# A change to a kernel

A Trainium2 kernel in raw Bass. Each change is traced through the code before it is run; then its result is given, and at the end why.

## The inputs

From the reference program:

~~~python
kernel_name = 'mk_xattn_ffn_d1_seqx_r4_d366f7'
~~~

The reference program's inputs, by name, type and shape:

~~~text
x: float32 [2, 1024, 256]
ctx_1024: float32 [2, 77, 256]
L0_xattn_ln_m_g: float32 [256]
L0_xattn_ln_m_b: float32 [256]
L0_xattn_ln_l_g: float32 [256]
L0_xattn_ln_l_b: float32 [256]
L0_xattn_Wq: float32 [256, 1024]
L0_xattn_Wkv: float32 [256, 2048]
L0_xattn_Wout: float32 [1024, 256]
L0_ffn_group_centroids: float32 [8, 256]
L0_ffn_expert_centroids: float32 [32, 256]
L0_ffn_bias: float32 [32]
L0_ffn_wg: float32 [32, 256, 512]
L0_ffn_wu: float32 [32, 256, 512]
L0_ffn_wd: float32 [32, 512, 256]
L0_ffn_sg: float32 [256, 512]
L0_ffn_su: float32 [256, 512]
L0_ffn_sd: float32 [512, 256]
~~~

## The kernel

This version passes the check below. Parts that the changes do not touch are left out, as marked.

~~~python
from contextlib import ExitStack
import concourse.bass as bass
from concourse import mybir
F32 = mybir.dt.float32
F32R = mybir.dt.float32r
I32 = mybir.dt.int32
U32 = mybir.dt.uint32
ALU = mybir.AluOpType
ACT = mybir.ActivationFunctionType
AX = mybir.AxisListType
P = 128
class Chain:
    def __init__(self, eng, sem):
        self.eng, self.sem, self.n = eng, sem, 0
    def done(self, ins):
        self.n += 1
        ins.then_inc(self.sem, 1)
    def wait(self):
        self.eng.wait_ge(self.sem, self.n)
QUADS = 4
KEY_TILES = 9
TURNS = 8
TURNS_B = TURNS // 2
GROUPS = 4
GT = 4
LAST_D = QUADS - 1
LAST_T = TURNS - 1
FILLS = 5
SCATTERS = GT * 4
WPIECES = 3
HIDS = 4
NCHUNKS = 4
KEY_PIECES = 3
def turn_slots():
    slots = []
    for d in range(QUADS):
        n, ahead = (d + 1) % QUADS, -int(d == LAST_D)
        prev, behind = (d - 1) % QUADS, int(d == 0)
        pp = n // 2
        project = n % 2 == 0
        def nxt(*ev):
            return ev, ahead
        def own(*ev):
            return ev, 0
        def old(*ev):
            return ev, behind
        def values(make, block, kts):
            return [make("av", block, kt) for kt in kts]
        def project_q():
            return [nxt("q", pp, n % 2), nxt("hi", "q", pp, n % 2, (0, 1))]
        def project_k(i):
            return [nxt("k", pp, i), nxt("hi", "k", pp, i, (0, 1))]
        q_again, q_low = nxt("hi", "q", pp, n % 2, (2, 3)), nxt("lo", "q", pp, n % 2)
        k_low = [nxt("lo", "k", pp, i) for i in range(3)]
        first_values = values(own, d, (0, 1, 2))
        more_values = values(own, d, (3, 4, 5))
        last_values = values(old, prev, (6, 7, 8))
        own_max = [own("max", d, 1, i) for i in range(4)]
        next_max = [nxt("max", n, 0, i) for i in range(4)]
        out = [old("out", prev, i) for i in range(2)]
        after = {(0, 8): [own("row", d, 1), old("sum", prev)],
                 (1, 1): [],
                 (1, 2): [old("norm", prev), next_max[0]],
                 (1, 3): first_values + [next_max[1]],
                 (1, 4): [out[0], next_max[2]],
                 (0, 7): last_values[2:]}
        if project:
            after[0, 0] = [own_max[0]] + project_k(0) + [own_max[1], k_low[0]]
            after[0, 2] = project_k(2) + [own_max[2], k_low[2]]
            after[0, 3] = project_k(1) + [k_low[1]]
            after[0, 5] = project_q() + [q_again] + last_values[:2] + [q_low, own_max[3]]
            after[1, 5] = [nxt("v", pp, 0), next_max[3]]
            after[1, 6] = more_values + [nxt("row", n, 0), out[1]]
            after[1, 7] = [nxt("v", pp, 1)]
            after[1, 8] = [nxt("v", pp, 2)]
        else:
            after[0, 0] = [own_max[0]] + project_q()
            after[0, 1] = [own_max[1]]
            after[0, 2] = [q_again]
            after[0, 3] = [own_max[2], q_low]
            after[0, 4] = last_values[:2]
            after[0, 5] = [own_max[3]]
            after[1, 6] = [out[1], next_max[3]]
            after[1, 7] = more_values + [nxt("row", n, 0)]
        if d == 0:
            after[1, 1] = [own("w", 1)] + after[1, 1]
        if d == 2:
            after[1, 1] = [(("w", 0), -1)] + after[1, 1]
        for h in range(2):
            for kt in range(KEY_TILES):
                slots.append([own("st", d, h, kt)] + ([own("add", d, h, kt)] if kt else []) + after.get((h, kt), []))
    return slots
def extra_events():
    extra = {}
    def put(block, h, kt, place, *events):
        extra.setdefault((block // QUADS, block % QUADS, h, kt), []).extend((place, ev) for ev in events)
    def a(block, *events):
        put(block, 1, 3, "mid", *events)
    def b(block, *events):
        put(block, 1, 7 - block % 2, "row", *events)
    def c(block, *events):
        put(block, 0, 5, "end", *events)
    def d(block, *events):
        put(block, 1, 8, "end", *events)
    def ring(block, *events):
        put(block, 1, 0, "end", *events)
    def ring_early(block, *events):
        put(block, 0, 3, "end", *events)
    for j in range(FILLS):
        put(1 + j, 0, 6, "end", ("fill", j))
    a(0, ("cenn",))
    for i in range(4):
        a(6 + 2 * i, ("zs", i))
        ring(7 + 2 * i, ("zt", i))
        a(7 + 2 * i, ("ze", i))
        d(7 + 2 * i, ("zl", i))
    a(16, ("stat_a", 0))
    b(16, ("stat_b", 0))
    a(17, ("stat_a", 1))
    b(17, ("stat_b", 1))
    put(17, 1, 7, "end", ("root", 0), ("root", 1))
    a(18, ("norm_a", 0))
    b(18, ("norm_b", 0))
    d(18, ("norm_c", 0))
    ring(19, ("turned", 0, 0))
    a(19, ("low", 0, 0))
    b(19, ("norm_a", 1))
    d(19, ("norm_b", 1))
    ring_early(20, ("turned", 0, 1))
    c(20, ("low", 0, 1))
    ring(20, ("score", 0))
    a(20, ("scored", 0), ("top", 0))
    b(20, ("mask_a", 0))
    d(20, ("mask_b", 0))
    a(21, ("best_a", 0))
    b(21, ("best_b", 0))
    d(21, ("norm_c", 1))
    put(22, 0, 4, "end", ("gexp", 0))
    c(22, ("hot_a", 0))
    a(22, ("hot_b", 0))
    b(22, ("hot_c", 0))
    d(22, ("gates", 0))
    ring(23, ("pos", 0))
    a(23, ("places_a", 0))
    b(23, ("places_b", 0))
    ring_early(24, ("turned", 1, 0))
    c(24, ("low", 1, 0))
    ring(24, ("turned", 1, 1))
    a(24, ("low", 1, 1))
    ring(25, ("score", 1))
    a(25, ("scored", 1), ("top", 1))
    b(25, ("mask_a", 1))
    d(25, ("mask_b", 1))
    c(26, ("best_a", 1))
    a(26, ("best_b", 1), ("hot_a", 1))
    b(26, ("hot_b", 1))
    d(26, ("hot_c", 1))
    put(26, 1, 4, "end", ("gexp", 1))
    ring(27, ("pos", 1))
    a(27, ("places_a", 1))
    b(27, ("gates", 1))
    d(27, ("places_b", 1))
    spots = [(0, 2), (0, 7), (1, 2), (1, 7)]
    for i in range(SCATTERS):
        put(24 + i // 4, *spots[i % 4], "end", ("scat", 0, i))
        put(28 + i // 4, *spots[i % 4], "end", ("scat", 1, i))
    put(30, 0, 6, "end", ("wload", 0))
    put(30, 1, 3, "end", ("ws", 0))
    d(30, ("wl", 0))
    put(31, 0, 0, "end", ("wload", 1))
    put(31, 0, 5, "end", ("ws", 1))
    put(31, 1, 1, "end", ("wl", 1))
    put(31, 1, 5, "end", ("stat_a", 2))
    put(31, 1, 6, "end", ("stat_b", 2), ("wload", 2))
    put(31, 1, 8, "end", ("root", 2))
    return extra
def whole_plan():
    before = [("w", 0), ("kv", 0), ("zn",), ("k", 0, 0), ("hi", "k", 0, 0, (0, 1)), ("q", 0, 0), ("kv", 1),
              ("lo", "k", 0, 0), ("hi", "q", 0, 0, (0, 1)), ("hi", "q", 0, 0, (2, 3)), ("zc",), ("k", 0, 2),
              ("lo", "q", 0, 0), ("hi", "k", 0, 2, (0, 1)), ("k", 0, 1), ("lo", "k", 0, 2), ("bstat", 0),
              ("hi", "k", 0, 1, (0, 1)), ("bstat", 1), ("lo", "k", 0, 1), ("max", 0, 0, 0), ("v", 0, 0),
              ("max", 0, 0, 1), ("v", 0, 1), ("max", 0, 0, 2), ("v", 0, 2), ("max", 0, 0, 3), ("row", 0, 0)]
    plan = [(ev, 0) for ev in before]
    slots, extra = turn_slots(), extra_events()
    ahead = [ev for slot in slots for ev, back in slot if back == -1]
    assert set(ahead) <= set(before), set(ahead) - set(before)
    for T in range(TURNS):
        for slot in slots:
            more = extra.get((T,) + slot[0][0][1:], [])
            for n, (ev, back) in enumerate(slot):
                place = "row" if ev[0] == "row" else "mid" if n == len(slot) - 1 else None
                plan += [(new, T) for at, new in more if at == place]
                late = (ev, T - back) == (("out", LAST_D - 1, 1), LAST_T)
                if 0 <= T - back < TURNS and not late:
                    plan.append((ev, T - back))
                    if (ev, T - back) == (("out", LAST_D - 1, 0), LAST_T):
                        plan.append((("out", LAST_D - 1, 1), LAST_T))
                elif T == 0 and ev[0] == "out":
                    plan.append((("cen", ev[2]), 0))
            plan += [(new, T) for at, new in more if at == "end"]
    end = [ev for slot in slots for ev, back in slot if back == 1]
    assert [ev[0] for ev in end] == ["av"] * 3 + ["sum", "norm", "out", "out"]
    scats = [[("scat", g, i) for i in range(SCATTERS)] for g in range(GROUPS)]
    av, total, norm, outs = end[:3], end[3], end[4], end[5:]
    def hidden(c, ht):
        return [("up", c, ht), ("silu", c, ht)] + ([("high", c, ht - 1)] if ht else []) + \
               [("hid", c, ht)] + ([("lowh", c, ht - 1)] if ht else [])
    def last(c):
        return [("high", c, HIDS - 1), ("lowh", c, HIDS - 1)] + \
               ([("up", c + 1, 0), ("silu", c + 1, 0), ("hid", c + 1, 0)] if c < NCHUNKS - 1 else []) + \
               [("down", c), ("accout", c)]
    tail = av + [("up", 0, 0), ("norm_a", 2), ("norm_b", 2), total, ("silu", 0, 0), ("hid", 0, 0), ("up", 0, 1),
                 ("turned", 2, 0), ("turned", 2, 1), norm, ("silu", 0, 1), ("low", 2, 0), ("low", 2, 1), ("norm_c", 2),
                 ("hid", 0, 1), ("up", 0, 2), ("score", 2)] + outs
    tail += [("silu", 0, 2), ("high", 0, 0), ("lowh", 0, 0), ("scored", 2), ("hid", 0, 2), ("ws", 2), ("wl", 2),
             ("stat_a", 3), ("stat_b", 3), ("up", 0, 3), ("root", 3), ("high", 0, 1), ("lowh", 0, 1), ("top", 2),
             ("silu", 0, 3), ("high", 0, 2), ("lowh", 0, 2), ("hid", 0, 3), ("mask_a", 2), ("mask_b", 2),
             ("high", 0, 3), ("lowh", 0, 3), ("best_a", 2), ("best_b", 2), ("up", 1, 0), ("down", 0), ("accout", 0),
             ("norm_a", 3), ("norm_b", 3), ("silu", 1, 0), ("hid", 1, 0), ("turned", 3, 0), ("turned", 3, 1),
             ("hot_a", 2), ("up", 1, 1), ("hot_b", 2), ("hot_c", 2), ("low", 3, 0), ("low", 3, 1), ("gexp", 2),
             ("norm_c", 3), ("silu", 1, 1), ("high", 1, 0), ("hid", 1, 1), ("lowh", 1, 0), ("score", 3), ("pos", 2),
             ("up", 1, 2), ("gates", 2), ("places_a", 2), ("places_b", 2)] + scats[2]
    tail += [("silu", 1, 2), ("high", 1, 1), ("hid", 1, 2), ("lowh", 1, 1), ("up", 1, 3), ("scored", 3), ("top", 3),
             ("silu", 1, 3), ("high", 1, 2), ("hid", 1, 3), ("lowh", 1, 2), ("mask_a", 3), ("mask_b", 3),
             ("best_a", 3), ("best_b", 3)] + last(1) + [("hot_a", 3), ("hot_b", 3), ("hot_c", 3), ("gexp", 3)]
    tail += hidden(2, 1) + [("pos", 3), ("gates", 3), ("places_a", 3), ("places_b", 3)] + scats[3]
    tail += hidden(2, 2) + hidden(2, 3) + last(2)
    for ht in range(HIDS):
        tail += (hidden(3, ht) if ht else []) + ([("ws1", ht)] if ht < WPIECES else [])
    tail += last(3)[:-1] + [("feed",), ("erow", 0), ("erow", 1)] + last(3)[-1:]
    return plan + [(ev, LAST_T) for ev in tail]
ROUTE_KINDS = ("turned", "score", "pos")
JOB_KINDS = ("k", "q", "v", "row", "sum", "out", "cen", "zt", "erow") + ROUTE_KINDS
def xattn_moe(nc, x, ctx_in, ln_m_g, ln_m_b, ln_l_g, ln_l_b, Wq, Wkv, Wout, group_c, expert_c, e_bias,
              wg, wu, wd, sg, su, sd, out):
    B, S, D = x.shape
    CT = ctx_in.shape[1]
    INNER = Wq.shape[1]
    DH = 64
    H = INNER // DH
    HP = H // 2
    DT = D // P
    QT_N = S // P
    NT = B * QT_N
    NTOK = B * S
    KEYS = S + CT
    KT_N = QT_N + 1
    G, E = group_c.shape[0], expert_c.shape[0]
    TOPG, TOPK = G // 2, 4
    PER_G = E // G
    HID = wg.shape[2]
    HT = HID // P
    CAP = max(1, int(NTOK / E * TOPK * 1.25))
    CAP_TILES = [(c, min(P, CAP - c)) for c in range(0, CAP, P)]
    CTL = len(CAP_TILES)
    SLOTS = E * CAP
    RW = D + 16
    TOK, GATES, IDS = D, D + 1, D + 1 + TOPK
    EPS = 1e-5
    GE = G + E
    FP = 64
    FJ = CAP // FP
    GTOK = GT * P
    PLAN = whole_plan()
    SCORES = [ev for ev, T in PLAN if ev[0] == "st" and T == 0]
    JOB, HI_N = {}, {}
    ROUTE_RING = 1 << 20
    jobs, route_jobs = 0, 0
    for ev, T in PLAN:
        if ev[0] in ROUTE_KINDS and ev[1] >= GROUPS // 2:
            JOB[ev, T] = ROUTE_RING + route_jobs
            route_jobs += 1
        elif ev[0] in JOB_KINDS:
            JOB[ev, T] = jobs
            jobs += 1
        if ev[0] == "down":
            for i in range(4):
                JOB["y", ev[1], i] = jobs
                jobs += 1
        if ev[0] == "hi" and ev[4][-1] == (1 if ev[1] == "k" else 3):
            HI_N[ev[1:4], T] = len(HI_N) + 1
    TURNED_IN = [T for ev, T in PLAN if ev[0] == "turned" and ev[2] == DT - 1]
    J_EXPERT = JOB[("erow", 0), LAST_T]
    assert J_EXPERT % 2 == 0 and jobs == J_EXPERT + DT
    assert DT == 2 and KT_N == KEY_TILES and TOPG == TOPK and B == 2 and TURNS == HP and HT == HIDS
    assert FJ == FILLS and FJ * FP == CAP and NT == GROUPS * GT
    NCHUNK = NTOK // 512
    O_T = QUADS
    MAX_T = O_T * 8
    PIECE = -(-(KEYS - 1) // KEY_PIECES) // 2 * 2
    PIECE_W = KEYS - (KEY_PIECES - 1) * PIECE
    assert PIECE_W >= PIECE and PIECE_W % 2 == 1 and PIECE_W < 512
    ST_T = O_T * 2 * KT_N
    ADD_T = O_T * 2 * (KT_N - 1)
    xslots = nc.dram_tensor("x_slots", [SLOTS + NTOK * TOPK, RW], F32, kind="Internal").ap()
    acc = nc.dram_tensor("acc_rows", [NTOK + CAP, D], F32, kind="Internal").ap()
    acc_halves = acc.rearrange("t (h d) -> (t h) d", h=2)
    assert CAP_TILES[-1][1] * 2 == P and D == 2 * P
    with ExitStack() as stack:
        def sb(name, shape, dt=F32):
            return stack.enter_context(nc.sbuf_tensor(name, shape, dt))
        def sem(name):
            return stack.enter_context(nc.semaphore(name))
        x_sb = sb("x_sb", [P, NT, D])
        spare = sb("spare", [P, 2 * 512])
        ctx_sb = spare[0:CT, 0:B * D].rearrange("p (t d) -> p t d", t=B)
        kvT = sb("kvT", [P, DT, B * KEYS])
        wout_sb = sb("wout_sb", [P, HP, D])
        ident4 = sb("ident4", [P, 4, P], F32R)
        mask4 = sb("mask4", [P, 4, P])
        W = DT * HID
        R_KV = 2 * DT * B * KEYS
        R_PAIR = 4 * (KEYS + 1)
        R_REST = 2 * R_PAIR + 4 * S + 2 * DT * 2 * P + 2 * P
        arena_r = sb("arena_r", [P, R_KV + R_REST], F32R)
        R_VALS = 2 * KT_N * 512
        arena = sb("arena", [P, R_VALS + 2 * KT_N * P + DT * 3 * P + 6 * 512])
        def carver(mem, start=0):
            at = [start]
            def carve(words, pattern=None, **dims):
                at[0] += words
                part = mem[:, at[0] - words:at[0]]
                return part.rearrange(pattern, **dims) if pattern else part
            return carve
        carve = carver(arena_r)
        kvT_hi, kvT_lo = (carve(DT * B * KEYS, "p (k n) -> p k n", k=DT) for _ in range(2))
        k1, k2 = [], []
        for _ in range(2):
            k1.append([carve(KEYS + 1) for _ in range(2)])
            k2.append([carve(KEYS + 1) for _ in range(2)])
        q1, q2 = ([carve(S) for _ in range(2)] for _ in range(2))
        w_hi, w_lo = (carve(DT * 2 * P, "p (k c n) -> p k c n", k=DT, c=2) for _ in range(2))
        neg = [carve(P) for _ in range(2)]
        carve = carver(arena)
        probsT = carve(2 * KT_N * 512, "p (a k n) -> p a k n", a=2, k=KT_N)
        vals = carve(2 * KT_N * P, "p (b k n) -> p b k n", b=2, k=KT_N)
        w_hp = carve(DT * 3 * P, "p (k c n) -> p k c n", k=DT, c=3)
        oT, rinv = (carve(512) for _ in range(2))
        R_SUM = R_VALS + 2 * KT_N * P + DT * 3 * P + 2 * 512
        rowsum = carve(4 * 512, "p (a h n) -> p a h n", a=2, h=2)
        z_sb = arena[:, 6144:6144 + QT_N * D].rearrange("p (t d) -> p t d", t=QT_N)
        zc_sb = arena[0:CT, 0:B * D].rearrange("p (t d) -> p t d", t=B)
        at_pair = [R_KV, R_KV + R_PAIR]
        over_kv = [i * B * KEYS for i in range(2 * DT)]
        at_hi = [[at_pair[0], at_pair[0] + W, at_pair[1]], [at_pair[1] + 2 * W, over_kv[0], over_kv[1]]]
        at_lo = [[at_pair[0] + 2 * W, at_pair[0] + 3 * W, at_pair[1] + W], [at_pair[1] + 3 * W, over_kv[2], over_kv[3]]]
        assert 4 * W <= R_PAIR and W <= S
        ws_hi, ws_lo = ([[arena_r[:, lo:lo + W] for lo in slot] for slot in at] for at in (at_hi, at_lo))
        carve = carver(arena_r, R_KV + 2 * R_PAIR)
        hid_hi, hid_lo = (carve(HT * 512, "p (k n) -> p k n", k=HT) for _ in range(2))
        xe_hi, xe_lo = (carve(DT * CAP, "p (k n) -> p k n", k=DT) for _ in range(2))
        assert 2 * HT * 512 == 4 * S and 2 * DT * CAP <= 2 * DT * 2 * P + 2 * P
        carve = carver(arena)
        w_raw = [carve(3 * W) for _ in range(2)]
        xg, y_sb = ([carve(CTL * n, "p (c n) -> p c n", c=CTL) for _ in range(2)] for n in (RW, D))
        silu = [carve(512) for _ in range(2)]
        assert 6 * W + 2 * CTL * (RW + D) + 2 * 512 <= R_VALS + KT_N * P
        shared_raw = [arena[:, R_VALS:R_VALS + W]]
        at_hid = [R_VALS + 2 * KT_N * P, R_VALS + KT_N * P, R_VALS + KT_N * P + 512, R_SUM]
        hid32 = [arena[:, lo:lo + 512] for lo in at_hid]
        hT_hi, hT_lo = kvT_hi[:, :, 0:NTOK], kvT_lo[:, :, 0:NTOK]
        def gate_up(pieces, i):
            return pieces[i].rearrange("p (k n) -> p k n", k=DT)
        def down_of(piece):
            return piece.rearrange("p (k n) -> p k n", k=HT)
        h_row = [kvT[:, g % 2, g // 2 * KEYS:g // 2 * KEYS + GT * RW].rearrange("p (t d) -> p t d", t=GT)
                 for g in range(GROUPS)]
        hT = [(kvT[:, 0, 0:DT * GTOK] if g == GROUPS - 1 else spare[:, 0:DT * GTOK])
              .rearrange("p (k n) -> p k n", k=DT) for g in range(GROUPS)]
        onehot, picked = ([hT[g][:, i, :].rearrange("p (t k e) -> p t k e", t=GT, k=TOPK) for g in range(GROUPS)]
                          for i in range(2))
        assert GT * RW <= KEYS and DT * GTOK <= KEYS and GTOK == GT * TOPK * E
        def h_tile(t):
            return h_row[t // GT][:, t % GT, 0:D]
        route = sb("route", [P, GT * (GE + 3 * E + G)])
        carve = carver(route)
        sc = carve(GT * GE, "p (t g) -> p t g", t=GT)
        masked, chosen, before = (carve(GT * E, "p (t e) -> p t e", t=GT) for _ in range(3))
        gmask = carve(GT * G, "p (t g) -> p t g", t=GT)
        fill = route[0:FP, 0:2 * RW].rearrange("p (j d) -> p j d", j=2)
        z_two = route[:, 0:2 * D].rearrange("p (t d) -> p t d", t=2)
        ident = sb("ident", [P, P])
        lower = sb("lower", [P, P])
        ones = sb("ones", [P, P])
        gb = sb("gb", [P, 4, DT])
        eps = sb("eps", [P, 1])
        bias_bc = sb("bias_bc", [P, E])
        cen = spare[0:GE, B * D:B * D + D]
        cstat = sb("cstat", [GE, 4])
        cT = sb("cT", [P, DT, GE])
        stats = sb("stats", [P, QT_N, 6])
        mv = sb("mv", [P, NT + B, 2])
        cstats = sb("cstats", [CT, B, 6])
        std = sb("std", [P, NT + B])
        rstd = sb("rstd", [P, NT + B])
        ssq = sb("ssq", [P, NT])
        rnorm = sb("rnorm", [P, NT])
        sq_junk = spare[0:GE, B * D + D:B * D + 2 * D]
        pos_of = sb("pos_of", [P, GT, TOPK])
        carries = sb("carries", [P, E])
        top8 = sb("top8", [P, NT, 8])
# ... lines 402 to 405 left out
        dropslot = sb("dropslot", [P, NT, TOPK])
        slot = sb("slot", [P, NT, TOPK], I32)
        ids = sb("ids", [P, 2, CTL], I32)
        slot_gate = sb("slot_gate", [P, 2, CTL])
# ... lines 410 to 414 left out
        ROWK = [slice(0, DH), slice(DH, P)]
        OTHER = [slice(DH, P), slice(0, DH)]
        MROW = [slice(DH, DH + 4), slice(0, 4)]
        K2ROWS = [DH + 4, P]
        ps_m = stack.enter_context(nc.psum_tensor("ps_m", [P, 3, 512], F32))
        ps_st = stack.enter_context(nc.psum_tensor("ps_st", [P, 2, 512], F32))
        ps_o = stack.enter_context(nc.psum_tensor("ps_o", [P, 512], F32))
        ps_t = [stack.enter_context(nc.psum_tensor(f"ps_t{i}", [P, 512], F32)) for i in range(2)]
# ... lines 423 to 427 left out
        small_in, wout_in, w_in = (sem(n) for n in ("small_in", "wout_in", "w_in"))
# ... lines 429 to 451 left out
        o_ready, o_free, o_normed = (sem(n) for n in ("o_ready", "o_free", "o_normed"))
# ... lines 453 to 458 left out
        def last_on_bank(jobs):
            return {jn % 2: jn for jn in sorted(jobs)}.values()
        def exp_of(T, d, h, kt):
            return T * ST_T + SCORES.index(("st", d, h, kt)) + 1 + 2
        def add_of(T, d, h, kt):
            return T * ADD_T + (d * 2 + h) * (KT_N - 1) + kt
        def bank_of(j):
            return route_bank[j % 2] if j >= ROUTE_RING else ps_t[j % 2][:, :]
        def free_of(j):
            return (route_free if j >= ROUTE_RING else job_free)[j % 2]
        def ready_of(j):
            return (route_ready if j >= ROUTE_RING else job_ready)[j % 2]
        def bank_free(eng, j, more=0):
            eng.wait_ge(free_of(j), j % ROUTE_RING // 2 + 1 + more)
        def job_done(eng, j, more=0):
            eng.wait_ge(free_of(j), j % ROUTE_RING // 2 + 2 + more)
        def job_filled(eng, j, more=0):
            eng.wait_ge(ready_of(j), j % ROUTE_RING // 2 + 1 + more)
        def pair_of(T, pp):
            return 2 * (T % TURNS_B) + pp
        block = stack.enter_context(nc.Block())
        @block.sync
        def _(sp):
# ... lines 482 to 491 left out
            def load_pair(hp):
                for i, (w, col) in enumerate(((Wq, 0), (Wkv, 0), (Wkv, INNER))):
                    sp.dma_start(w_hp[:, :, i, :],
                                 w[:, hp * P + col:(hp + 1) * P + col].rearrange("(k p) n -> p k n", p=P))\
                      .then_inc(w_in, 16)
# ... lines 497 to 499 left out
            spare_rows = xslots[0:SLOTS, :].rearrange("(e j p) d -> j p e d", e=E, p=FP)
            def load_weights(slot, *parts):
                for i, w in enumerate(parts):
                    sp.dma_start(w_raw[slot][:, i * W:(i + 1) * W].rearrange("p (k n) -> p k n", n=w.shape[-1]),
                                 w).then_inc(ew_in[slot], 16)
            def load_down(slot, w):
                sp.dma_start(down_of(w_raw[slot][:, 2 * W:3 * W]), w).then_inc(down_in[slot], 16)
            def of_expert(w, e):
                return w[bass.ds(e, 1)].rearrange("o (k p) n -> p (o k) n", p=P)
            def rows_of(par, e):
                sp.dma_start(xg[par][:, 0:CTL - 1, :],
                             xslots[bass.ds(e * CAP, (CTL - 1) * P), :].rearrange("(c p) d -> p c d", p=P))\
                  .then_inc(rows_in[par], 16)
                lo, rows = CAP_TILES[-1]
                sp.dma_start(xg[par][0:rows, CTL - 1, :], xslots[bass.ds(e * CAP + lo, rows), :])\
                  .then_inc(rows_in[par], 16)
                sp.dma_start(xg[par][rows:P, CTL - 1, D:RW], xslots[bass.ds(e * CAP + lo, rows), D:RW])\
                  .then_inc(rows_in[par], 16)
            for n, (ev, T) in enumerate(PLAN):
                if ev[0] == "k" and ev[2] == 1 and (T or ev[1]):
                    pp = ev[1]
                    sp.wait_ge(pair_hi, max(HI_N[("k", pp, i), T] for i in range(3)))
                    for h in range(2):
                        sp.dma_start(k2[pp][h][ROWK[h], 0:KEYS].bitcast(F32), k1[pp][h][ROWK[h], 0:KEYS].bitcast(F32))\
                            .then_inc(copies_in[pp], 16)
                if ev[0] == "v" and ev[2] == 2 and 2 * T + ev[1] + 1 < 2 * TURNS:
                    job_filled(sp, JOB[ev, T])
                    nxt = 2 * T + ev[1] + 1
                    load_pair(pair_of(nxt // 2, nxt % 2))
                if ev[0] == "fill":
                    j = ev[1]
# ... lines 531 to 534 left out
                if ev == ("wload", 0):
                    sp.wait_ge(o_ready, LAST_T * O_T + 2)
                    sp.dma_start(gate_up(shared_raw, 0), sg.rearrange("(k p) n -> p k n", p=P)).then_inc(ew_in[0], 16)
                if ev == ("wload", 1):
                    sp.wait_ge(w_lo_done, 1)
                    sp.dma_start(gate_up(shared_raw, 0), su.rearrange("(k p) n -> p k n", p=P)).then_inc(ew_in[0], 16)
                if ev == ("wload", 2):
                    sp.wait_ge(o_ready, TURNS * O_T)
                    sp.wait_ge(added, add_of(LAST_T, LAST_D, 0, 5))
                    load_down(0, sd.rearrange("(k p) n -> p k n", p=P))
                if ev[0] == "sum" and n > PLAN.index((("wload", 2), LAST_T)):
                    job_filled(sp, JOB[ev, T])
                    sp.wait_ge(added, add_of(LAST_T, LAST_D, 1, KT_N - 1))
                    load_weights(1, *(of_expert(w, 0) for w in (wg, wu)))
                    load_down(1, of_expert(wd, 0))
# ... lines 550 to 558 left out
            def feed(par, turn, weights):
                e = turn * 2 + par
                if weights:
                    sp.wait_ge(w_lo_done, turn * (2 * WPIECES) + par * WPIECES)
                    load_weights((par + 1) % 2, *(of_expert(w, e) for w in (wg, wu)))
                sp.wait_ge(job_ready[1], (J_EXPERT // 2 - 2 + 1) + e)
                sp.wait_ge(ids_done, e * 3 + 3)
                rows_of(par, e)
                if weights:
                    if not isinstance(turn, int):
                        sp.wait_ge(ey_ready, (e - 1) * CTL)
                    load_down((par + 1) % 2, of_expert(wd, e))
# ... lines 571 to 579 left out
        def _(pool):
# ... lines 581 to 618 left out
            for ev, T in PLAN:
# ... lines 620 to 640 left out
                if kind == "norm":
                    job_done(pool, JOB[("sum", ev[1]), T])
                    pool.wait_ge(o_free, T * O_T + ev[1] + 2)
                    pool.tensor_tensor(oT[:, :], oT[:, :], rinv[:, :], ALU.mult).then_inc(o_normed, 1)
# ... lines 645 to 653 left out
                if kind == "scat":
# ... lines 655 to 660 left out
                    pool.indirect_dma_start(
                        out=xslots[:, :],
                        out_offset=bass.IndirectOffsetOnAxis(ap=slot[:, g * GT + t, k:k + 1].bitcast(U32), axis=0),
                        in_=h_row[g][:, t, :], in_offset=None).then_inc(xslots_out, 16)
            pool.wait_ge(acc_in, 16 * NCHUNK)
            def add(par, turn):
                e = turn * 2 + par
                pool.wait_ge(ysb_ready, e * CTL + CTL + 2)
                pool.sem_inc(pool_step, 1)
                for c in range(CTL):
                    dst, w = (acc_halves, P) if c == CTL - 1 else (acc, D)
                    pool.indirect_dma_start(
                        out=dst[:, :], in_=y_sb[par][:, c, 0:w], in_offset=None, compute_op=ALU.add,
                        out_offset=bass.IndirectOffsetOnAxis(ap=ids[:, par, c:c + 1].bitcast(U32), axis=0))\
                        .then_inc(add_out, 16)
                pool.wait_ge(add_out, (e + 1) * 16 * CTL)
                pool.sem_inc(ysb_free, 1)
# ... lines 678 to 681 left out
        def _(pe):
# ... lines 683 to 690 left out
            def product(ps, pairs):
                for n, (a, m) in enumerate(pairs):
                    mm = pe.matmul(ps, a, m, start=(n == 0), stop=(n == len(pairs) - 1))
                return mm
            def split_pairs(a_hi, a_lo, m_hi, m_lo):
                return [(a_hi, m_hi), (a_hi, m_lo), (a_lo, m_hi)]
            pe.wait_ge(pair_consts, 1)
            def up(slot, width, ht, x_hi, x_lo, g0):
                pe.wait_ge(gu_free, g0 + ht + 1)
                c = slice(ht * P, (ht + 1) * P)
                for i, bank in enumerate((ps_m, ps_st)):
                    w_h, w_l = gate_up(ws_hi[slot], i), gate_up(ws_lo[slot], i)
                    mm = product(bank[:, ht % 2, 0:width],
                                 [p for k in range(DT)
                                  for p in split_pairs(w_h[:, k, c], w_l[:, k, c], x_hi(k), x_lo(k))])
                mm.then_inc(gu_ready, 1)
            def down(slot, tiles, banks, g0, claim, done):
                d_h, d_l, d_raw = down_of(ws_hi[slot][2]), down_of(ws_lo[slot][2]), down_of(w_raw[slot][:, 2 * W:3 * W])
                order = [(k, c) for k in range(HT) for c in range(2)]
                order += [(k, c) for c in range(2, len(tiles)) for k in range(HT)]
# ... lines 711 to 727 left out
            for ev, T in PLAN:
                kind, a = ev[0], ev[1] if len(ev) > 1 else None
                batch = T // TURNS_B
                if (ev, T) in JOB:
# ... lines 732 to 734 left out
                    if jn == ROUTE_RING + 1:
                        pe.wait_ge(o_free, TURNS * O_T + 1)
                if kind == "zc":
                    pe.wait_ge(z_ready, 3)
# ... lines 739 to 750 left out
                if kind in ("k", "q"):
# ... lines 752 to 755 left out
                    if T % TURNS_B == 0 and pp == 0 and kind == "k":
                        if i == 2 and batch == 0:
                            pe.wait_ge(ctx_ready, DT)
                        elif batch == 0:
                            pe.wait_ge(kv_split[0], DT * (i + 1))
                        elif i == 0:
                            pe.wait_ge(kv_split[1], 4)
                    lo += batch * KEYS
                    c = int(kind == "k")
                    if w == CT:
                        pairs = [(w_hp[:, k, c, :], kvT[:, k, lo:lo + w]) for k in range(DT)]
# ... lines 767 to 779 left out
                if kind == "max":
# ... lines 781 to 793 left out
                    mm.then_inc(max_ready, 1)
                if kind == "row":
                    _, d, h = ev
                    pe.wait_ge(max_done, T * MAX_T + d * 8 + h * 4 + 4 + 1)
                    pe.matmul(bank[:, :], neg[h], ident4[:, :, :].rearrange("p a n -> p (a n)"),
                              start=True, stop=True).then_inc(ready_of(jn), 1)
                if kind == "st":
# ... lines 801 to 816 left out
                    if kt == 0:
                        job_done(pe, JOB[("row", d, h), T])
                    pe.matmul(ps_st[0:rows, n % 2, :], k2[pp][h][kr, r], q2[h][kr, c:c + 512],
                              start=False, stop=True).then_inc(st_ready, 1)
                if kind == "av":
# ... lines 822 to 831 left out
                    if kt == KT_N - 1:
                        mm.then_inc(o_ready, 1)
                if kind == "sum":
                    pe.wait_ge(added, add_of(T, a, 1, KT_N - 1))
                    for h in range(2):
# ... lines 837 to 889 left out
            def turn_rows(par, turn):
                pe.wait_ge(rows_in[par], turn * 48 + 48)
                for k in range(DT):
                    jj = J_EXPERT + par * DT + k
                    bank_free(pe, jj, turn * DT)
                    for c, (lo, rows) in enumerate(CAP_TILES):
                        mm = pe.transpose(ps_t[jj % 2][:, lo:lo + rows], xg[par][0:rows, c, k * P:(k + 1) * P],
                                          ident[0:rows, 0:rows])
                    mm.then_inc(job_ready[jj % 2], 1)
            def expert_up(par, turn):
                e = turn * 2 + par
                pe.wait_ge(w_lo_done, e * WPIECES + 2 * WPIECES - 1)
                for k in range(DT):
                    job_done(pe, J_EXPERT + par * DT + k, turn * DT)
                for ht in range(HT):
                    up((par + 1) % 2, CAP, ht, lambda k: xe_hi[:, k, :], lambda k: xe_lo[:, k, :],
                       NCHUNK * HT + turn * (2 * HT) + par * HT)
            def expert_down(par, turn):
                pe.wait_ge(w_lo_done, turn * (2 * WPIECES) + (par + 2) * WPIECES)
                y0 = turn * (2 * CTL) + par * CTL
                down((par + 1) % 2, CAP_TILES,
                     [ey_bank[(par * CTL + c) % 2][:, 0:P if c == CTL - 1 else D] for c in range(CTL)],
                     NCHUNK * HT + turn * (2 * HT) + par * HT,
                     lambda c: pe.wait_ge(ysb_ready, y0 + c + 1), [ey_ready] * CTL)
# ... lines 914 to 927 left out
        def _(dve):
# ... lines 929 to 936 left out
            def spread(src, sts, lo, n, rows=P):
                for t in range(n):
                    seq.done(dve.bn_stats(sts[0:rows, t, :], src[0:rows, t, :]))
                seq.wait()
                for t in range(n):
                    seq.done(dve.bn_aggr(mv[0:rows, lo + t, :], sts[0:rows, t, :]))
                seq.wait()
                dve.sem_inc(var_ready, 1)
            def scaled(dst, src, lo, n, rows=P):
                for t in range(n):
                    seq.done(dve.tensor_scalar(dst[0:rows, t, :], src[0:rows, t, :], mv[0:rows, lo + t, 0:1],
                                               rstd[0:rows, lo + t:lo + t + 1], ALU.subtract, ALU.mult))
                seq.wait()
            def second_variance(t, roots_in):
                dve.wait_ge(std_ready, roots_in)
                seq.done(dve.reciprocal(rstd[:, t], std[:, t]))
                seq.wait()
                for _ in range(2):
                    seq.done(dve.tensor_tensor(mv[:, t, 1], mv[:, t, 1], rstd[:, t], ALU.mult))
                    seq.wait()
                dve.sem_inc(var_ready, 1)
            def both_norms(t, roots_in):
                dve.wait_ge(std_ready, roots_in)
                seq.done(dve.reciprocal(std[:, t], std[:, t]))
                seq.wait()
                seq.done(dve.tensor_tensor(rstd[:, t], rstd[:, t], std[:, t], ALU.mult))
                seq.wait()
# ... lines 964 to 976 left out
            def low_hid(n):
                dve.wait_ge(hid_hi_done, n + 1)
                ht = n % HT
                dve.tensor_tensor(hid_lo[:, ht, :], hid32[ht][:, :], hid_hi[:, ht, :].bitcast(F32), ALU.subtract)\
                   .then_inc(hid_done, 1)
            def top4(g, src, width):
                for i in range(GT):
                    seq.done(dve.max(top8[:, g * GT + i, :], src[:, i, 0:width]))
                seq.wait()
                for i in range(GT):
                    t = g * GT + i
                    seq.done(dve.max_index(top8i[:, t, :], top8[:, t, :], src[:, i, 0:width]))
                seq.wait()
                seq.done(dve.tensor_copy(topf[:, group(g), :], top8i[:, group(g), 0:TOPK]))
                seq.wait()
            def group(g):
                return slice(g * GT, (g + 1) * GT)
            def hot(g, dst, width):
                seq.done(dve.tensor_tensor(dst, topf[:, group(g), :].unsqueeze(3).broadcast_to([P, GT, TOPK, width]),
                                           iota_e[:, 0:width].unsqueeze(1).unsqueeze(1)
                                           .broadcast_to([P, GT, TOPK, width]), ALU.is_equal))
                seq.wait()
            def mask_groups_a(g):
                gh = picked[g][:, :, :, 0:G]
                hot(g, gh, G)
                seq.done(dve.tensor_reduce(gmask, gh.rearrange("p t k g -> p t g k"), AX.X, ALU.add))
                seq.done(dve.tensor_tensor(sc[:, :, G:GE], sc[:, :, G:GE],
                                           bias_bc[:, :].unsqueeze(1).broadcast_to([P, GT, E]), ALU.add))
                seq.wait()
            def mask_groups_b(g):
                m4 = masked.rearrange("p t (g i) -> p t g i", i=PER_G)
                seq.done(dve.tensor_tensor(m4, sc[:, :, G:GE].rearrange("p t (g i) -> p t g i", i=PER_G),
                                           gmask.unsqueeze(3).broadcast_to([P, GT, G, PER_G]), ALU.mult))
                seq.wait()
                seq.done(dve.tensor_scalar(gmask, gmask, -1.0, 1e9, ALU.add, ALU.mult))
                seq.wait()
                seq.done(dve.tensor_tensor(m4, m4, gmask.unsqueeze(3).broadcast_to([P, GT, G, PER_G]), ALU.add))
                seq.wait()
            def best_experts(g):
                seq.done(dve.tensor_tensor(keep[:, group(g), :], top8[:, group(g), 0:TOPK],
                                           top8[:, group(g), 0:1].broadcast_to([P, GT, TOPK]), ALU.subtract))
                seq.wait()
                dve.sem_inc(gate_in, 1)
            def count_experts(g):
                if g:
                    seq.done(dve.tensor_copy(before[:, 0, :], carries[:, :]))
                else:
                    seq.done(dve.memset(before[:, 0, :], 0.0))
                seq.wait()
                for i in range(1, GT):
                    seq.done(dve.tensor_tensor(before[:, i, :], before[:, i - 1, :], chosen[:, i - 1, :], ALU.add))
                    seq.wait()
                dve.sem_inc(chosen_ready, 1)
                if g < GROUPS - 1:
                    seq.done(dve.tensor_tensor(carries[:, :], before[:, GT - 1, :], chosen[:, GT - 1, :], ALU.add))
# ... lines 1032 to 1045 left out
            def places_a(g, jn):
                h = group(g)
                job_filled(dve, jn)
                pos = bank_of(jn)[:, 0:GT * E].rearrange("p (t e) -> p t e", t=GT)
                dve.tensor_tensor(picked[g], onehot[g], pos.unsqueeze(2).broadcast_to([P, GT, TOPK, E]), ALU.mult)\
                   .then_inc(free_of(jn), 1)
                job_done(dve, jn)
                seq.done(dve.tensor_reduce(pos_of[:, :, :], picked[g], AX.X, ALU.add))
                seq.wait()
            def places_b(g):
# ... lines 1056 to 1064 left out
                seq.wait()
                seq.done(dve.tensor_tensor(slot[:, h, :], posk[:, h, :], dropslot[:, h, :], ALU.add))
                seq.wait()
                dve.sem_inc(slots_ready, 1)
# ... lines 1069 to 1083 left out
            for ev, T in PLAN:
# ... lines 1085 to 1159 left out
                if kind == "max":
# ... lines 1161 to 1163 left out
                    dve.tensor_reduce(neg[h][:, c:c + 1], ps_m[:, :, 0:PIECE_W], AX.XY, ALU.max, negate=True)\
                       .then_inc(max_done, 1)
                if kind == "row":
                    _, d, h = ev
                    r = MROW[h]
                    c = d % 2 * 512
                    job_filled(dve, jn)
                    dve.tensor_tensor(q2[h][r, c:c + 512], bank[r, :],
                                      mask4[r, :, :].rearrange("p a n -> p (a n)"), ALU.mult).then_inc(free, 1)
                if kind == "sum":
                    job_filled(dve, jn)
                    dve.reciprocal(rinv[:, :], bank[:, :]).then_inc(free, 1)
# ... lines 1176 to 1275 left out
                if kind == "ws1":
                    weights_lo_1 = slice(a * W, (a + 1) * W)
                    dve.wait_ge(w_hi_done, WPIECES + a + 1)
                    dve.tensor_tensor(ws_lo[1][a], w_raw[1][:, weights_lo_1], ws_hi[1][a].bitcast(F32),
                                      ALU.subtract).then_inc(w_lo_done, 1)
            def weights_lo(slot, idx, piece):
                dve.wait_ge(w_hi_done, idx + 1)
                dve.tensor_tensor(ws_lo[slot][piece], w_raw[slot][:, piece * W:(piece + 1) * W],
                                  ws_hi[slot][piece].bitcast(F32), ALU.subtract).then_inc(w_lo_done, 1)
            def hidden(g0, width, between=None):
                split = width // P * P
                def low(ht):
                    dve.wait_ge(hid_hi_done, g0 + ht + 1)
                    dve.tensor_tensor(hid_lo[:, ht, 0:split], hid32[ht][:, 0:split],
                                      hid_hi[:, ht, 0:split].bitcast(F32), ALU.subtract).then_inc(hid_done, 1)
# ... lines 1291 to 1300 left out
            def rows_lo(par, turn):
                for k in range(DT):
                    jn = J_EXPERT + par * DT + k
                    dve.wait_ge(xe_hi_done, turn * (2 * DT) + par * DT + k + 1)
                    dve.tensor_tensor(xe_lo[:, k, :], bank_of(jn)[:, 0:CAP], xe_hi[:, k, :].bitcast(F32),
                                      ALU.subtract).then_inc(free_of(jn), 1)
            def slot_gates(par, turn):
                e = turn * 2 + par
                dve.wait_ge(rows_in[par], turn * 48 + 48)
                dve.wait_ge(ysb_free, e + 1)
                dve.tensor_copy(ids[:, par, 0:CTL - 1], xg[par][:, 0:CTL - 1, TOK]).then_inc(ids_done, 1)
                dve.tensor_scalar(ids[:, par, CTL - 1:CTL], xg[par][:, CTL - 1, TOK:TOK + 1], 2.0, half_row[:, 0:1],
                                  ALU.mult, ALU.add).then_inc(ids_done, 1)
                dve.scalar_tensor_tensor(picks[:, :, :], xg[par][:, :, IDS:IDS + TOPK], iota_e[:, bass.ds(e, 1)],
                                         xg[par][:, :, GATES:GATES + TOPK], ALU.is_equal, ALU.mult)\
                   .then_inc(picked_up, 1)
                dve.wait_ge(picked_up, e + 1)
                dve.tensor_reduce(slot_gate[:, par, :], picks[:, :, :], AX.X, ALU.add).then_inc(ids_done, 1)
            def expert(par, turn, more=True):
                n = turn * (2 * WPIECES) + (par + 2) * WPIECES
                hidden(NCHUNK * HT + turn * (2 * HT) + par * HT, CAP,
                       (lambda ht: ht < 2 and weights_lo(par, n + ht, ht)) if more else None)
                slot_gates(par, turn)
                if more:
                    rows_lo((par + 1) % 2, turn + par)
                    for piece in range(2, WPIECES):
                        weights_lo(par, n + piece, piece)
# ... lines 1328 to 1333 left out
        def _(act):
# ... lines 1335 to 1338 left out
            def root(n, lo, cnt, rows=P):
                act.wait_ge(var_ready, n)
                act.activation(std[0:rows, lo:lo + cnt], mv[0:rows, lo:lo + cnt, 1], ACT.Sqrt, bias=eps[0:rows, :])\
                   .then_inc(std_ready, 1)
# ... lines 1343 to 1352 left out
            def high_hid(n):
                act.wait_ge(gu_free, n + 2 + 1)
                act.activation(hid_hi[:, n % HT, :], hid32[n % HT][:, :], ACT.Copy).then_inc(hid_hi_done, 1)
            act.wait_ge(pair_consts, 1)
            for ev, T in PLAN:
# ... lines 1358 to 1448 left out
                if kind == "ws1":
# ... lines 1450 to 1453 left out
                    act.activation(ws_hi[1][a], w_raw[1][:, a * W:(a + 1) * W], ACT.Copy).then_inc(w_hi_done, 1)
            def weights_hi(slot, piece):
                act.activation(ws_hi[slot][piece], w_raw[slot][:, piece * W:(piece + 1) * W], ACT.Copy)\
                   .then_inc(w_hi_done, 1)
            def activate(g0, width, between=None):
                split = width // P * P
                def high(ht):
                    act.wait_ge(gu_free, g0 + ht + 2 + 1)
                    act.activation(hid_hi[:, ht, 0:split], hid32[ht][:, 0:split], ACT.Copy)\
                       .then_inc(hid_hi_done, 1)
# ... lines 1464 to 1472 left out
            def rows_hi(par, turn):
                for k in range(DT):
                    jn = J_EXPERT + par * DT + k
                    job_filled(act, jn, turn * DT)
                    act.activation(xe_hi[:, k, :], bank_of(jn)[:, 0:CAP], ACT.Copy).then_inc(xe_hi_done, 1)
            def expert(par, turn, more=True):
                def first_pieces(ht):
                    if ht == 0:
                        act.wait_ge(ew_in[par], turn * 32 + 64)
                    if ht < 2:
                        weights_hi(par, ht)
                def y_out(c):
                    w = P if c == CTL - 1 else D
                    act.wait_ge(ey_ready, turn * (2 * CTL) + par * CTL + c + 1)
                    act.activation(y_sb[par][:, c, 0:w], ey_bank[(par * CTL + c) % 2][:, 0:w], ACT.Copy,
                                   scale=slot_gate[:, par, c:c + 1])\
                       .then_inc(ysb_ready, 1)
# ... lines 1490 to 1503 left out
_INS = ['x', 'ctx_1024', 'L0_xattn_ln_m_g', 'L0_xattn_ln_m_b', 'L0_xattn_ln_l_g', 'L0_xattn_ln_l_b', 'L0_xattn_Wq',
        'L0_xattn_Wkv', 'L0_xattn_Wout', 'L0_ffn_group_centroids', 'L0_ffn_expert_centroids', 'L0_ffn_bias',
        'L0_ffn_wg', 'L0_ffn_wu', 'L0_ffn_wd', 'L0_ffn_sg', 'L0_ffn_su', 'L0_ffn_sd']
def kernel(**inputs):
# ... lines 1508 to 1513 left out
    for name in _INS:
        a = _np.ascontiguousarray(inputs[name])
        arrays[f"in_{name}_dram"] = a
        args.append(nc.dram_tensor(f"in_{name}_dram", a.shape, _mybir.dt.from_np(a.dtype), kind="ExternalInput").ap())
    out = nc.dram_tensor("out_0_dram", inputs['x'].shape, F32, kind="ExternalOutput").ap()
# ... lines 1519 to 1522 left out
~~~

## The check

Each version is built for the chip and then run in the instruction-level simulator with its race detector on. The run must end, and the outputs must be finite and agree with the reference within bounds. A version can fail by a data race, a semaphore race, a deadlock, NaN or inf, wrong values, a read of memory that it has not written, or a refusal by the build. The simulator fills memory that was never written with NaN and refuses most reads of bytes that still belong to an earlier tile. The race detector takes semaphore waits and drains, with what follows from them, as order. Queue order serves between TensorE's matmuls and transposes, except in the row-tile case below; on another engine it does not order a compute instruction's write after an earlier compute instruction's read, whatever the distance. It also counts as data races, when nothing orders them, two engines on one PSUM bank and 32-partition quadrant, reads included; two matmuls from different row tiles of one tiling mode into one bank and quadrant; and two Pool instructions in which different Q7 cores both read or both write the same 16 partitions, the cores being counted from each operand's start partition. A wait on an engine's compute instruction covers its earlier compute instructions. Most reads of SBUF or PSUM bytes last written under another tensor's name are refused, padding included.

## Change 1, to the kernel above

~~~diff
--- before.py
+++ after.py
@@ -62,13 +62,12 @@
                  (1, 1): [],
                  (1, 2): [old("norm", prev), next_max[0]],
                  (1, 3): first_values + [next_max[1]],
-                 (1, 4): [out[0], next_max[2]],
-                 (0, 7): last_values[2:]}
+                 (1, 4): [out[0], next_max[2]]}
         if project:
             after[0, 0] = [own_max[0]] + project_k(0) + [own_max[1], k_low[0]]
             after[0, 2] = project_k(2) + [own_max[2], k_low[2]]
             after[0, 3] = project_k(1) + [k_low[1]]
-            after[0, 5] = project_q() + [q_again] + last_values[:2] + [q_low, own_max[3]]
+            after[0, 5] = project_q() + [q_again] + last_values + [q_low, own_max[3]]
             after[1, 5] = [nxt("v", pp, 0), next_max[3]]
             after[1, 6] = more_values + [nxt("row", n, 0), out[1]]
             after[1, 7] = [nxt("v", pp, 1)]
@@ -78,7 +77,7 @@
             after[0, 1] = [own_max[1]]
             after[0, 2] = [q_again]
             after[0, 3] = [own_max[2], q_low]
-            after[0, 4] = last_values[:2]
+            after[0, 4] = last_values
             after[0, 5] = [own_max[3]]
             after[1, 6] = [out[1], next_max[3]]
             after[1, 7] = more_values + [nxt("row", n, 0)]
~~~

### Trace

1. The diff, in order.
 - Hunk 1: the `(0, 7): last_values[2:]` entry leaves `after`. It held `av(prev, 8)`, which reads `probsT` and `vals`, accumulates into `ps_o` and increments `o_ready`.
 - Hunk 2 (`project`, d = 1, 3): `after[0, 5]` takes all three `av` events, kt 6, 7, 8, before `q_low` and `own_max[3]`.
 - Hunk 3 (d = 0, 2): `after[0, 4]` takes all three.
 Only the place of `av(prev, 8)` in the plan alters; no buffer, shape or semaphore is new.

2. Do the plan's own assertions still hold? `end` collects the events with `back == 1`, all from d = 0. There n = 1, so `project` is false. The order is `after[0, 4]` = av 6, 7, 8, then `old("sum")` at (0, 8), `norm` at (1, 2), `out` at (1, 4) and (1, 6). That equals `["av"] * 3 + ["sum", "norm", "out", "out"]`. `end[:3]` stays kt 6, 7, 8, so the tail is unchanged. The `ahead` set has no `av`. Slot (0, 7) becomes `[st, add]`, and `after.get((h, kt), [])` covers the missing key.

3. Do numbered resources shift? `JOB_KINDS` contains neither `av` nor `hi`; job numbers count kinds whose mutual order is unchanged. `HI_N` counts `hi` events only, `SCORES` only `st`. So `exp_of`, `add_of`, ring parities and `HI_N` keep their values.

4. Do the extras shift against their slots? Place "mid" is tied to `len(slot) - 1`; it is used through `a` at (1, 3), untouched. Place "row" needs a row event in (1, 6) or (1, 7), untouched. `scat` at (0, 7) uses "end", which still fires after `add`. Nothing is lost or doubled.

5. Are the inputs of the earlier `av(prev, 8)` made by then? It needs both heads' probabilities for kt 8. The last, `st(prev, 1, 8)`, is in the final slot of the previous block. In a middle trip, T = 3, d = 2, the plan reads st(1,1,8), …, st(2,0,0) to st(2,0,4), then av(1,6), av(1,7), av(1,8). Six scores of PE work lie after the producing score's start. `ps_st` has two banks, so st(2,0,4) can enter its bank only after the exponential of st(2,0,2), and that follows the exponential of st(1,1,8) on ScalarE. The exact wait in the `av` body is omitted; this ordering supports it in either branch, and for d = 1, 3 the move lies one slot later still.

6. Does `vals` hold tile 8? `v(pp, 2)` is at (1, 8) of the block before the pair's first block; the earliest use is one block later, (0, 4) or (0, 5) of the second block. For pair 0 of T = 0 it is in `before`. A whole block separates them. The reverse hazard, `v` for the next use overwriting `vals`, benefits from an earlier read: av(3, 8) is now in d = 0 (0, 4), while `v(1, …)` begins at d = 1 (1, 5).

7. Could `probsT` be overwritten early? The exponential of st(d, 0, 8) replaces kt 8 of the old block. `av(prev, 8)` stood before st(0, 8) and still does; a wait on that score's `st_ready` covers PE's earlier matmuls. kt 6 and 7 stay where they were relative to st(0, 6).

8. Is `ps_o` or `oT` hit sooner than its readers allow? The group opens at (1, 3) or later, kt 0 to 8 stay consecutive in number, and no other `ps_o` write appears between. `o_ready` rises earlier, so the evacuation into `oT` may start earlier. The last readers of old `oT` are `out(prev-1, 0/1)` on PE at (1, 4) and (1, 6) of the preceding block. The `o_ready` increment comes from a later PE matmul, which completes after them: the Trainium skill's TensorE page says matmuls start and complete in program order. Pool's `norm` write precedes those `out` reads.

9. Does an earlier `o_ready` release a load too soon? `("wload", 0)` at (30, 0, 6) waits for `LAST_T * O_T + 2` = 30, reached only when av(1, 8) of T = 7 is complete. `shared_raw` lies in `vals[0]`, used by blocks 0 and 1, all finished at 30. `wload 2` waits for 32, from the unchanged tail.

10. Can a cycle arise? PE's new stop needs the exponentials of an older block, which depend on PE work already issued. A consumer placed at the event on any engine sees every needed producer earlier in the shared plan. At T = 0, d = 0 the old events are skipped by `0 <= T - back`.

11. Weighing: no fault was found. The riskiest access is the earlier evacuation into `oT`, closed by `mm.then_inc(o_ready, 1)` after the `out` matmuls in PE order. The remaining doubt is the omitted `av` and copy bodies. The forecast is a pass.

Verdict before the run: it passes the check (chance of passing: 90 in 100).

### Result

The version passed the check. It also gave the right result on a Trainium2 chip.

## Why change 1 passed

A near version failed with a data race:

~~~text
RaceCondition: Single-core race (core 0)
WRITE(arena) without proper synchronization with prior op READ(arena) which is PE instruction #422, but this WRITE is only synchronized with PE instructions through #414.
Prior Instruction I-2867 :  PE Matmult wait:S[wout_in]>=16 out=[dt.float32@ps_t0_set:[[512, 128], [1, 256]]] in=[dt.float32@wout_sb_set:[[2048, 128], [1, 256]], dt.float32@arena_set+12544:[[15360, 128], [1, 128]]] start_tensor_calc=True stop_tensor_calc=True tile_size=(128, 128) tile_position=(0, 0) 
[cut]
~~~

From that version to this one:

~~~diff
--- before.py
+++ after.py
@@ -58,8 +58,6 @@
         own_max = [own("max", d, 1, i) for i in range(4)]
         next_max = [nxt("max", n, 0, i) for i in range(4)]
-        out = [old("out", prev, 0)]
-        out_b = ("out", (d - 2) % QUADS, 1), int(d < 2)
-        after = {(0, 7): [out_b],
-                 (0, 8): [own("row", d, 1), old("sum", prev)],
+        out = [old("out", prev, i) for i in range(2)]
+        after = {(0, 8): [own("row", d, 1), old("sum", prev)],
                  (1, 1): [],
                  (1, 2): [old("norm", prev), next_max[0]],
@@ -72,5 +70,5 @@
             after[0, 5] = project_q() + [q_again] + last_values + [q_low, own_max[3]]
             after[1, 5] = [nxt("v", pp, 0), next_max[3]]
-            after[1, 6] = more_values + [nxt("row", n, 0)]
+            after[1, 6] = more_values + [nxt("row", n, 0), out[1]]
             after[1, 7] = [nxt("v", pp, 1)]
             after[1, 8] = [nxt("v", pp, 2)]
@@ -82,5 +80,5 @@
             after[0, 4] = last_values
             after[0, 5] = [own_max[3]]
-            after[1, 6] = [next_max[3]]
+            after[1, 6] = [out[1], next_max[3]]
             after[1, 7] = more_values + [nxt("row", n, 0)]
         if d == 0:
@@ -192,12 +190,13 @@
                 place = "row" if ev[0] == "row" else "mid" if n == len(slot) - 1 else None
                 plan += [(new, T) for at, new in more if at == place]
-                if 0 <= T - back < TURNS:
+                late = (ev, T - back) == (("out", LAST_D - 1, 1), LAST_T)
+                if 0 <= T - back < TURNS and not late:
                     plan.append((ev, T - back))
                     if (ev, T - back) == (("out", LAST_D - 1, 0), LAST_T):
                         plan.append((("out", LAST_D - 1, 1), LAST_T))
-                elif T == 0 and ev[0] == "out" and ev[1] == LAST_D:
+                elif T == 0 and ev[0] == "out":
                     plan.append((("cen", ev[2]), 0))
             plan += [(new, T) for at, new in more if at == "end"]
-    end = [ev for slot in slots for ev, back in slot if back == 1 and ev != ("out", LAST_D - 1, 1)]
+    end = [ev for slot in slots for ev, back in slot if back == 1]
     assert [ev[0] for ev in end] == ["av"] * 3 + ["sum", "norm", "out", "out"]
     scats = [[("scat", g, i) for i in range(SCATTERS)] for g in range(GROUPS)]
~~~

The riskiest place is the reuse of `oT`. `av(prev, 8)` ends with `mm.then_inc(o_ready, 1)`, and moving it from (0, 7) to (0, 4) or (0, 5) lets the next fill of `oT` begin earlier. It holds because every `out` matmul that reads the old `oT` is planned before that `av`. `out[0]` is at (1, 4) and `out[1]` at (1, 6) of the preceding block. The TensorE skill page says matmuls start and complete in program order, so `o_ready` covers those reads.

The near version breaks exactly this. It puts `out_b`, which is `("out", (d - 2) % QUADS, 1)`, at (0, 7), behind the already advanced `last_values`. The read then follows the matmul that raises `o_ready`.

The message fits. `oT` starts at 9216 + 2304 + 768 = 12288 words, so the read at `arena_set+12544` is `oT` + 256, with `wout_sb` as the other operand: an `out` matmul, PE #422. The write is ordered only through #414, likely the `av` behind `o_ready`. The writer is not named; likely it is the copy of `ps_o` into `oT`, whose line is left out.

The trace in hindsight. Step 8 decided it: it placed both `out` reads before the `av` that raises `o_ready` and cited TensorE order. One count is loose and one place is false, neither decisive. Step 5 says "Six scores of PE work lie after the producing score's start"; five follow st(1,1,8), six counting it. Step 6 gives the earliest use as "(0, 4) or (0, 5) of the second block"; a pair's second block is d = 1 or 3, so it is (0, 5). Steps 5 and 8 leaned on the left-out `av` and copy bodies; the pass settles that doubt for this version. The trace did not discuss the `late` case, where `out(2, 1)` of the last turn directly follows `out(2, 0)`, still ahead of the tail's `av`.

To carry over. When a matmul that raises a buffer's ready semaphore is moved earlier in a TensorE plan, check that every matmul still reading the buffer to be overwritten stays ahead of it, since the semaphore covers only earlier instructions.
